# A change to a kernel

A Trainium2 kernel in Tile. Each change is traced through the code before it is run; then its result is given, and at the end why.

## The inputs

From the reference program:

~~~python
kernel_name = 'mk_adj_resnorm_d2_adj_512_1a5dda'
def setup_inputs(seed: int = 0):
    np.random.seed(seed)
    _w = jnp.asarray
    def _rec_inputs():
        import jax
        import jax.numpy as jnp
        _gk = jax.random.key(seed)
        x = 7.22e-05 + 1 * jax.random.normal(jax.random.fold_in(_gk, 1), (128, 128, 512), jnp.float32)
        _w = (1.0 + jnp.arange(128, dtype=jnp.float32)) ** -0.5
        _w = _w / _w.mean()
        _pij = jnp.clip(0.03125 * _w[:, None] * _w[None, :], 0.0, 1.0)
        _a = jax.random.uniform(jax.random.fold_in(_gk, 2), (128, 128, 128)) < _pij
        adj = _a.astype(jnp.int32)
        return x, adj
    x, adj = _rec_inputs()
    def _L0_gnn_setup():
        import jax, jax.numpy as jnp
        import numpy as np
        EMBED_DIM = 512
        N_HEADS = 8
        HEAD_DIM = EMBED_DIM // N_HEADS
        NEG_INF = -1000000000.0
        key = jax.random.key(seed)
        ks = jax.random.split(key, 10)
        bs, n_agents = (64, 256)
        inputs = jax.random.normal(ks[0], (bs, n_agents, EMBED_DIM), dtype=jnp.float32)
        adj = jax.random.randint(ks[1], (bs, n_agents, n_agents), 0, 2, dtype=jnp.int32)
        s = 1.0 / np.sqrt(EMBED_DIM)
        Wq = jax.random.normal(ks[2], (EMBED_DIM, EMBED_DIM), dtype=jnp.float32) * s
        Wk = jax.random.normal(ks[3], (EMBED_DIM, EMBED_DIM), dtype=jnp.float32) * s
        Wv = jax.random.normal(ks[4], (EMBED_DIM, EMBED_DIM), dtype=jnp.float32) * s
        Wo = jax.random.normal(ks[5], (EMBED_DIM, EMBED_DIM), dtype=jnp.float32) * s
        bq = jnp.zeros((EMBED_DIM,), jnp.float32)
        bk = jnp.zeros((EMBED_DIM,), jnp.float32)
        bv = jnp.zeros((EMBED_DIM,), jnp.float32)
        bo = jnp.zeros((EMBED_DIM,), jnp.float32)
        return {'inputs': inputs, 'adj': adj, 'Wq': Wq, 'bq': bq, 'Wk': Wk, 'bk': bk, 'Wv': Wv, 'bv': bv, 'Wo': Wo, 'bo': bo}
    _L0_gnn_all = _L0_gnn_setup()
    _L0_gnn_in = {k: v for k, v in _L0_gnn_all.items() if k in ('Wq', 'bq', 'Wk', 'bk', 'Wv', 'bv', 'Wo', 'bo', )}
    del _L0_gnn_all
    def _L1_gnn_setup():
        import jax, jax.numpy as jnp
        import numpy as np
        ALPHA = 0.2
        MASK_VAL = -1000000000.0
        key = jax.random.key(seed)
        k1, k2, k3, k4 = jax.random.split(key, 4)
        B, N, F_in, F_out = (8, 2048, 512, 512)
        h = jax.random.normal(k1, (B, N, F_in), dtype=jnp.float32)
        adj = jax.random.randint(k2, (B, N, N), 0, 2, dtype=jnp.int32)
        def xavier(k, shape, gain=1.414):
            fan_in, fan_out = (shape[0], shape[1])
            bound = gain * np.sqrt(6.0 / (fan_in + fan_out))
            return jax.random.uniform(k, shape, jnp.float32, -bound, bound)
        W = xavier(k3, (F_in, F_out))
        a = xavier(k4, (2 * F_out, 1))
        return {'h': h, 'adj': adj, 'W': W, 'a': a}
    _L1_gnn_all = _L1_gnn_setup()
    _L1_gnn_in = {k: v for k, v in _L1_gnn_all.items() if k in ('W', 'a', )}
    del _L1_gnn_all
    return {
        "x": x,
        "adj": adj,
        "L0_gnn_Wq": _L0_gnn_in["Wq"],
        "L0_gnn_bq": _L0_gnn_in["bq"],
        "L0_gnn_Wk": _L0_gnn_in["Wk"],
        "L0_gnn_bk": _L0_gnn_in["bk"],
        "L0_gnn_Wv": _L0_gnn_in["Wv"],
        "L0_gnn_bv": _L0_gnn_in["bv"],
        "L0_gnn_Wo": _L0_gnn_in["Wo"],
        "L0_gnn_bo": _L0_gnn_in["bo"],
        "L1_gnn_W": _L1_gnn_in["W"],
        "L1_gnn_a": _L1_gnn_in["a"],
    }
~~~

## The kernel

This version passes the check below.

~~~python
from contextlib import ExitStack
import concourse.bass as bass
import concourse.tile as tile
from concourse import mybir
from concourse.masks import make_identity
from concourse._compat import with_exitstack
F32 = mybir.dt.float32
I32 = mybir.dt.int32
AF = mybir.ActivationFunctionType
ALU = mybir.AluOpType
AX = mybir.AxisListType
N_BATCH = 128
@with_exitstack
def tile_two_graph_layers(ctx: ExitStack, tc: tile.TileContext, x, adj, wq, bq, wk, bk, wv, bv, wo, bo, w, a, out,
                          n_batch=N_BATCH):
    nc = tc.nc
    P = 128
    D = x.shape[2]
    NC = D // P
    H = 8
    DH = D // H
    G = 4
    NG = n_batch // G
    NEG = -1.0e9
    EPS = 1e-5
    ALPHA = 0.2
    const = ctx.enter_context(tc.tile_pool(name="const", bufs=1))
    two = ctx.enter_context(tc.tile_pool(name="two", bufs=2))
    small = ctx.enter_context(tc.tile_pool(name="small", bufs=4))
    ps_big = ctx.enter_context(tc.tile_pool(name="ps_big", bufs=2, space=bass.MemoryType.PSUM))
    ps = ctx.enter_context(tc.tile_pool(name="ps", bufs=4, space=bass.MemoryType.PSUM))
    X, ADJ, MASK, XT, QT, KT, V, PR, PRT, OT, X1, EI, EJ, AT, RI, ATT, ZT = ({} for _ in range(17))
    def load(g):
        X[g] = two.tile([P, G, D], F32, tag="x", name=f"x_{g}", bufs=4)
        ADJ[g] = two.tile([P, G, P], I32, tag="adj", name=f"adj_{g}", bufs=4)
        b0 = g * G
        nc.sync.dma_start(X[g], x[b0:b0 + G].rearrange("b n d -> n b d"))
        nc.sync.dma_start(ADJ[g], adj[b0:b0 + G].rearrange("b n m -> n b m"))
    load(0)
    ident = const.tile([P, P], F32, tag="ident", name="ident")
    make_identity(nc, ident)
    half = const.tile([P, 1], F32, tag="half", name="half")
    nc.gpsimd.memset(half, -0.5)
    def load_weight(src, name):
        t = const.tile([P, NC, D], F32, tag=name, name=name)
        nc.scalar.dma_start(t, src.rearrange("(c p) f -> p c f", p=P))
        return t
    def per_partition(src, name):
        t = const.tile([P, NC], F32, tag=name, name=name)
        nc.gpsimd.dma_start(t, src.rearrange("(c p) -> p c", p=P))
        return t
    def on_all_partitions(src, offset, name):
        t = const.tile([P, D], F32, tag=name, name=name)
        nc.gpsimd.dma_start(t, bass.AP(tensor=src.tensor, offset=src.offset + offset, ap=[[0, P], [1, D]]))
        return t
    wq_sb = load_weight(wq, "wq")
    wk_sb = load_weight(wk, "wk")
    wv_sb = load_weight(wv, "wv")
    wo_sb = load_weight(wo, "wo")
    w_sb = load_weight(w, "w")
    bq_sb = per_partition(bq, "bq")
    bk_sb = per_partition(bk, "bk")
    bv_bc = on_all_partitions(bv, 0, "bv")
    bo_bc = on_all_partitions(bo, 0, "bo")
    qscale = 1.0 / DH ** 0.5
    bqs = const.tile([P, NC], F32, tag="bqs", name="bqs")
    nc.vector.tensor_scalar_mul(bqs, bq_sb, qscale)
    wa_bc = []
    for s in range(2):
        a_bc = two.tile([P, D], F32, tag="o", name=f"a_bc{s}")
        nc.gpsimd.dma_start(a_bc, bass.AP(tensor=a.tensor, offset=a.offset + s * D, ap=[[0, P], [1, D]]))
        wa = const.tile([P, NC], F32, tag=f"wa{s}", name=f"wa{s}")
        for c in range(NC):
            scr = two.tile([P, D], F32, tag="y", name=f"wa_scr{s}_{c}")
            nc.vector.scalar_tensor_tensor(scr, w_sb[:, c, :], 1.0, a_bc, op0=ALU.mult, op1=ALU.mult,
                                           accum_out=wa[:, c:c + 1])
        rep = two.tile([P, NC, P], F32, tag="scr", name=f"wa_rep{s}")
        nc.vector.tensor_copy(rep, wa.unsqueeze(2).to_broadcast([P, NC, P]))
        p = ps.tile([P, NC, P], F32, tag="ps", name=f"pwa{s}")
        for c in range(NC):
            nc.tensor.transpose(p[:, c, :], rep[:, c, :], ident)
        t = const.tile([P, D], F32, tag=f"wa_bc{s}", name=f"wa_bc{s}")
        nc.vector.tensor_copy(t, p.rearrange("p c k -> p (c k)"))
        wa_bc.append(t)
    def layer_norm(dst, src, name):
        st = small.tile([P, nc.vector.BN_STATS_DIM], F32, tag="st", name=f"st_{name}")
        mv = small.tile([P, nc.vector.BN_AGGR_DIM], F32, tag="mv", name=f"mv_{name}")
        rstd = small.tile([P, 1], F32, tag="rstd", name=f"rstd_{name}")
        nc.vector.bn_stats(st, src)
        nc.vector.bn_aggr(mv, st)
        nc.gpsimd.tensor_scalar(rstd, mv[:, 1:2], EPS, None, op0=ALU.add)
        nc.gpsimd.tensor_tensor(rstd, rstd, half, op=ALU.pow)
        nc.vector.tensor_scalar(dst, src, mv[:, 0:1], rstd, op0=ALU.subtract, op1=ALU.mult)
    def x_transpose(b):
        g, i = divmod(b, G)
        if i == 0:
            MASK[g] = two.tile([P, G, P], I32, tag="mask", name=f"mask_{g}", bufs=3)
            nc.vector.tensor_scalar(MASK[g], ADJ[g], 0.0, None, op0=ALU.is_gt)
            XT[g] = two.tile([P, NC, G, P], F32, tag="xT", name=f"xT_{g}")
        p = ps.tile([P, NC, P], F32, tag="ps", name=f"pxT_{b}")
        for c in range(NC):
            nc.tensor.transpose(p[:, c, :], X[g][:, i, c * P:(c + 1) * P], ident)
        nc.vector.tensor_copy(XT[g][:, :, i, :], p)
    def heads_on_partitions(g, f, store, w_t, bias, scale, name):
        if f == 0:
            store[g] = two.tile([P, NC, G, P], F32, tag=name, name=f"{name}_{g}")
        p = ps.tile([P, G, P], F32, tag="ps", name=f"p{name}_{g}_{f}")
        for c in range(NC):
            nc.tensor.matmul(p, w_t[:, c, f * P:(f + 1) * P], XT[g][:, c, :, :],
                             start=(c == 0), stop=(c == NC - 1))
        nc.scalar.activation(store[g][:, f, :, :], p, AF.Identity, bias=bias[:, f:f + 1], scale=scale)
    def values(b):
        g, i = divmod(b, G)
        p = ps.tile([P, D], F32, tag="ps", name=f"pv_{b}")
        for c in range(NC):
            nc.tensor.matmul(p, XT[g][:, c, i, :], wv_sb[:, c, :], start=(c == 0), stop=(c == NC - 1))
        V[b] = two.tile([P, D], F32, tag="v", name=f"v_{b}", bufs=6)
        nc.vector.tensor_add(V[b], p, bv_bc)
    def attention_weights(b):
        g, i = divmod(b, G)
        s = ps_big.tile([P, 2, H // 2, P], F32, tag="big", name=f"s_{b}")
        for hp in range(H // 2):
            for j in range(2):
                r = slice(j * DH, (j + 1) * DH)
                nc.tensor.matmul(s[:, j, hp, :], QT[g][r, hp, i, :], KT[g][r, hp, i, :], start=True, stop=True)
        pr = two.tile([P, H, P], F32, tag="pr", name=f"pr_{b}")
        nc.gpsimd.memset(pr, NEG)
        nc.vector.copy_predicated(pr, MASK[g][:, i, :].unsqueeze(1).to_broadcast([P, H, P]),
                                  s.rearrange("p j h k -> p (j h) k"))
        nmax = small.tile([P, H], F32, tag="nmax", name=f"nmax_{b}")
        nc.vector.tensor_reduce(nmax, pr, AX.X, ALU.max, negate=True)
        tot = small.tile([P, H], F32, tag="tot", name=f"tot_{b}")
        for h in range(H):
            nc.scalar.activation(pr[:, h, :], pr[:, h, :], AF.Exp, bias=nmax[:, h:h + 1], scale=1.0,
                                 accum_out=tot[:, h:h + 1])
        nc.vector.reciprocal(tot, tot)
        nc.gpsimd.tensor_tensor(pr, pr, tot.unsqueeze(2).to_broadcast([P, H, P]), op=ALU.mult)
        PR[b] = pr
    def attention_weights_t(b):
        pr = PR.pop(b)
        pT = ps_big.tile([P, 2, H // 2, P], F32, tag="big", name=f"ppT_{b}")
        for j in range(2):
            for hp in range(H // 2):
                nc.tensor.transpose(pT[:, j, hp, :], pr[:, j * (H // 2) + hp, :], ident)
        PRT[b] = two.tile([P, 2, H // 2, P], F32, tag="prT", name=f"prT_{b}")
        nc.scalar.copy(PRT[b], pT)
    def attention_values(b):
        prT, v = PRT.pop(b), V.pop(b)
        po = ps.tile([P, H // 2, P], F32, tag="ps", name=f"po_{b}")
        for hp in range(H // 2):
            for j in range(2):
                h = 2 * hp + j
                nc.tensor.matmul(po[j * DH:(j + 1) * DH, hp, :], v[:, h * DH:(h + 1) * DH], prT[:, j, hp, :],
                                 start=True, stop=True)
        OT[b] = two.tile([P, H // 2, P], F32, tag="oT", name=f"oT_{b}")
        nc.scalar.copy(OT[b], po)
    def attention_output(b):
        g, i = divmod(b, G)
        oT = OT.pop(b)
        py = ps.tile([P, D], F32, tag="ps", name=f"py_{b}")
        for c in range(NC):
            nc.tensor.matmul(py, oT[:, c, :], wo_sb[:, c, :], start=(c == 0), stop=(c == NC - 1))
        o = two.tile([P, D], F32, tag="o", name=f"o_{b}")
        nc.vector.tensor_add(o, py, bo_bc)
        nc.vector.scalar_tensor_tensor(o, o, 0.0, X[g][:, i, :], op0=ALU.max, op1=ALU.add)
        X1[b] = two.tile([P, D], F32, tag="x1", name=f"x1_{b}", bufs=4)
        layer_norm(X1[b], o, f"0_{b}")
        for s, store in ((1, EJ), (0, EI)):
            store[b] = small.tile([P, 1], F32, tag=f"e{s}", name=f"e{s}_{b}")
            scr = two.tile([P, D], F32, tag="scr", name=f"scr{s}_{b}")
            nc.vector.scalar_tensor_tensor(scr, X1[b], 1.0, wa_bc[s], op0=ALU.mult, op1=ALU.mult,
                                           accum_out=store[b])
    def graph_weights(b):
        g, i = divmod(b, G)
        pj = ps.tile([P, P], F32, tag="ps", name=f"pj_{b}")
        nc.tensor.transpose(pj, EJ.pop(b).to_broadcast([P, P]), ident)
        e = two.tile([P, P], F32, tag="e", name=f"e_{b}")
        nc.vector.tensor_scalar(e, pj, EI.pop(b), None, op0=ALU.add)
        nc.vector.scalar_tensor_tensor(e, e, ALPHA, e, op0=ALU.mult, op1=ALU.max)
        at = two.tile([P, P], F32, tag="at", name=f"at_{b}")
        nc.gpsimd.memset(at, NEG)
        nc.vector.copy_predicated(at, ADJ[g][:, i, :], e)
        nmax = small.tile([P, 1], F32, tag="nmax1", name=f"nmax1_{b}")
        nc.vector.tensor_reduce(nmax, at, AX.X, ALU.max, negate=True)
        tot = small.tile([P, 1], F32, tag="tot1", name=f"tot1_{b}")
        nc.scalar.activation(at, at, AF.Exp, bias=nmax, scale=1.0, accum_out=tot)
        RI[b] = small.tile([P, 1], F32, tag="ri", name=f"ri_{b}")
        nc.vector.reciprocal(RI[b], tot)
        AT[b] = at
    def graph_weights_t(b):
        p = ps.tile([P, P], F32, tag="ps", name=f"pat_{b}")
        nc.tensor.transpose(p, AT.pop(b), ident)
        ATT[b] = two.tile([P, P], F32, tag="attT", name=f"attT_{b}")
        nc.vector.tensor_copy(ATT[b], p)
    def graph_mix(b):
        attT = ATT.pop(b)
        p = ps.tile([P, NC, P], F32, tag="ps", name=f"pz_{b}")
        for c in range(NC):
            nc.tensor.matmul(p[:, c, :], X1[b][:, c * P:(c + 1) * P], attT, start=True, stop=True)
        ZT[b] = two.tile([P, NC, P], F32, tag="zT", name=f"zT_{b}")
        nc.scalar.copy(ZT[b], p)
    def graph_output(b):
        zT = ZT.pop(b)
        p = ps.tile([P, D], F32, tag="ps", name=f"ph_{b}")
        for c in range(NC):
            nc.tensor.matmul(p, zT[:, c, :], w_sb[:, c, :], start=(c == 0), stop=(c == NC - 1))
        r = RI.pop(b)
        t = two.tile([P, D], F32, tag="t", name=f"t_{b}")
        nc.scalar.activation(t, p, AF.Exp, scale=r)
        nc.gpsimd.tensor_scalar(t, t, 1.0, -1.0, op0=ALU.min, op1=ALU.add)
        y = two.tile([P, D], F32, tag="y", name=f"y_{b}")
        nc.vector.scalar_tensor_tensor(y, p, r, t, op0=ALU.mult, op1=ALU.max)
        nc.gpsimd.tensor_tensor(y, y, X1.pop(b), op=ALU.add)
        layer_norm(y, y, f"1_{b}")
        nc.sync.dma_start(out[b], y)
    def slot(t):
        def at(stage, b):
            if 0 <= b < n_batch:
                stage(b)
        i = t % G
        g = t // G + 1
        projecting = 0 <= g < NG
        if i == 0 and 0 < g + 2 < NG:
            load(g + 2)
        at(attention_weights, t)
        at(attention_weights_t, t - 1)
        at(x_transpose, t + 2 * G)
        if projecting:
            heads_on_partitions(g, i, QT, wq_sb, bqs, qscale, "qT")
        at(graph_weights, t - 2)
        at(attention_values, t - 1)
        if projecting:
            heads_on_partitions(g, i, KT, wk_sb, bk_sb, 1.0, "kT")
        at(graph_weights_t, t - 2)
        at(attention_output, t - 1)
        at(graph_mix, t - 2)
        if projecting:
            values(t + G)
        at(graph_output, t - 2)
    with tc.manual_schedule(engines={mybir.EngineType.PE}):
        for t in range(-2 * G, n_batch + 2):
            slot(t)
_INS = ["x", "adj", "L0_gnn_Wq", "L0_gnn_bq", "L0_gnn_Wk", "L0_gnn_bk", "L0_gnn_Wv", "L0_gnn_bv", "L0_gnn_Wo",
        "L0_gnn_bo", "L1_gnn_W", "L1_gnn_a"]
def kernel(**inputs):
    import numpy as _np
    import concourse.bacc as _bacc
    from concourse.bass_utils import run_bass_kernel_spmd as _run
    nc = _bacc.Bacc("TRN2", target_bir_lowering=False, num_devices=1)
    arrays, args = {}, []
    for name in _INS:
        v = _np.ascontiguousarray(inputs[name])
        arrays[f"in_{name}_dram"] = v
        args.append(nc.dram_tensor(f"in_{name}_dram", v.shape, mybir.dt.from_np(v.dtype), kind="ExternalInput").ap())
    shape = arrays["in_x_dram"].shape
    args.append(nc.dram_tensor("out_0_dram", shape, F32, kind="ExternalOutput").ap())
    with tile.TileContext(nc) as tc:
        tile_two_graph_layers(tc, *args)
    r = _run(nc, [arrays], core_ids=[0])
    return r.results[0]["out_0_dram"]
~~~

## The check

Each version is built for the chip and then run in the instruction-level simulator with its race detector on. The run must end, and the outputs must be finite and agree with the reference within bounds. A version can fail by a data race, a semaphore race, a deadlock, NaN or inf, wrong values, a read of memory that it has not written, or a refusal by the build. The simulator fills memory that was never written with NaN and refuses most reads of bytes that still belong to an earlier tile. Tile gives a tile its slot at its first write; tiles of one tag take their slots in the order in which the code first writes them, while other ready work may be reordered; a deadlock over slots is found when the kernel is built.

## Change 1, to the kernel above

~~~diff
--- before.py
+++ after.py
@@ -34,16 +34,21 @@
         X[g] = two.tile([P, G, D], F32, tag="x", name=f"x_{g}", bufs=4)
         ADJ[g] = two.tile([P, G, P], I32, tag="adj", name=f"adj_{g}", bufs=4)
         b0 = g * G
-        nc.sync.dma_start(X[g], x[b0:b0 + G].rearrange("b n d -> n b d"))
+        if g == 0:
+            for i in range(G):
+                nc.sync.dma_start(X[g][:, i, :], x[i])
+        else:
+            nc.sync.dma_start(X[g], x[b0:b0 + G].rearrange("b n d -> n b d"))
         nc.sync.dma_start(ADJ[g], adj[b0:b0 + G].rearrange("b n m -> n b m"))
     load(0)
     ident = const.tile([P, P], F32, tag="ident", name="ident")
     make_identity(nc, ident)
     half = const.tile([P, 1], F32, tag="half", name="half")
     nc.gpsimd.memset(half, -0.5)
-    def load_weight(src, name):
+    def load_weight(src, name, queue):
         t = const.tile([P, NC, D], F32, tag=name, name=name)
-        nc.scalar.dma_start(t, src.rearrange("(c p) f -> p c f", p=P))
+        for c in range(NC):
+            queue.dma_start(t[:, c, :], src[c * P:(c + 1) * P, :])
         return t
     def per_partition(src, name):
         t = const.tile([P, NC], F32, tag=name, name=name)
@@ -53,11 +58,11 @@
         t = const.tile([P, D], F32, tag=name, name=name)
         nc.gpsimd.dma_start(t, bass.AP(tensor=src.tensor, offset=src.offset + offset, ap=[[0, P], [1, D]]))
         return t
-    wq_sb = load_weight(wq, "wq")
-    wk_sb = load_weight(wk, "wk")
-    wv_sb = load_weight(wv, "wv")
-    wo_sb = load_weight(wo, "wo")
-    w_sb = load_weight(w, "w")
+    wq_sb = load_weight(wq, "wq", nc.scalar)
+    wk_sb = load_weight(wk, "wk", nc.sync)
+    wv_sb = load_weight(wv, "wv", nc.scalar)
+    wo_sb = load_weight(wo, "wo", nc.sync)
+    w_sb = load_weight(w, "w", nc.sync)
     bq_sb = per_partition(bq, "bq")
     bk_sb = per_partition(bk, "bk")
     bv_bc = on_all_partitions(bv, 0, "bv")
@@ -65,23 +70,6 @@
     qscale = 1.0 / DH ** 0.5
     bqs = const.tile([P, NC], F32, tag="bqs", name="bqs")
     nc.vector.tensor_scalar_mul(bqs, bq_sb, qscale)
-    wa_bc = []
-    for s in range(2):
-        a_bc = two.tile([P, D], F32, tag="o", name=f"a_bc{s}")
-        nc.gpsimd.dma_start(a_bc, bass.AP(tensor=a.tensor, offset=a.offset + s * D, ap=[[0, P], [1, D]]))
-        wa = const.tile([P, NC], F32, tag=f"wa{s}", name=f"wa{s}")
-        for c in range(NC):
-            scr = two.tile([P, D], F32, tag="y", name=f"wa_scr{s}_{c}")
-            nc.vector.scalar_tensor_tensor(scr, w_sb[:, c, :], 1.0, a_bc, op0=ALU.mult, op1=ALU.mult,
-                                           accum_out=wa[:, c:c + 1])
-        rep = two.tile([P, NC, P], F32, tag="scr", name=f"wa_rep{s}")
-        nc.vector.tensor_copy(rep, wa.unsqueeze(2).to_broadcast([P, NC, P]))
-        p = ps.tile([P, NC, P], F32, tag="ps", name=f"pwa{s}")
-        for c in range(NC):
-            nc.tensor.transpose(p[:, c, :], rep[:, c, :], ident)
-        t = const.tile([P, D], F32, tag=f"wa_bc{s}", name=f"wa_bc{s}")
-        nc.vector.tensor_copy(t, p.rearrange("p c k -> p (c k)"))
-        wa_bc.append(t)
     def layer_norm(dst, src, name):
         st = small.tile([P, nc.vector.BN_STATS_DIM], F32, tag="st", name=f"st_{name}")
         mv = small.tile([P, nc.vector.BN_AGGR_DIM], F32, tag="mv", name=f"mv_{name}")
@@ -91,6 +79,24 @@
         nc.gpsimd.tensor_scalar(rstd, mv[:, 1:2], EPS, None, op0=ALU.add)
         nc.gpsimd.tensor_tensor(rstd, rstd, half, op=ALU.pow)
         nc.vector.tensor_scalar(dst, src, mv[:, 0:1], rstd, op0=ALU.subtract, op1=ALU.mult)
+    wa_bc = []
+    def fold_a_into_w():
+        for s in range(2):
+            a_bc = two.tile([P, D], F32, tag="o", name=f"a_bc{s}")
+            nc.gpsimd.dma_start(a_bc, bass.AP(tensor=a.tensor, offset=a.offset + s * D, ap=[[0, P], [1, D]]))
+            wa = const.tile([P, NC], F32, tag=f"wa{s}", name=f"wa{s}")
+            for c in range(NC):
+                scr = two.tile([P, D], F32, tag="y", name=f"wa_scr{s}_{c}")
+                nc.vector.scalar_tensor_tensor(scr, w_sb[:, c, :], 1.0, a_bc, op0=ALU.mult, op1=ALU.mult,
+                                               accum_out=wa[:, c:c + 1])
+            rep = two.tile([P, NC, P], F32, tag="scr", name=f"wa_rep{s}")
+            nc.vector.tensor_copy(rep, wa.unsqueeze(2).to_broadcast([P, NC, P]))
+            p = ps.tile([P, NC, P], F32, tag="ps", name=f"pwa{s}")
+            for c in range(NC):
+                nc.tensor.transpose(p[:, c, :], rep[:, c, :], ident)
+            t = const.tile([P, D], F32, tag=f"wa_bc{s}", name=f"wa_bc{s}")
+            nc.vector.tensor_copy(t, p.rearrange("p c k -> p (c k)"))
+            wa_bc.append(t)
     def x_transpose(b):
         g, i = divmod(b, G)
         if i == 0:
@@ -114,7 +120,7 @@
         p = ps.tile([P, D], F32, tag="ps", name=f"pv_{b}")
         for c in range(NC):
             nc.tensor.matmul(p, XT[g][:, c, i, :], wv_sb[:, c, :], start=(c == 0), stop=(c == NC - 1))
-        V[b] = two.tile([P, D], F32, tag="v", name=f"v_{b}", bufs=6)
+        V[b] = two.tile([P, D], F32, tag="v", name=f"v_{b}", bufs=3)
         nc.vector.tensor_add(V[b], p, bv_bc)
     def attention_weights(b):
         g, i = divmod(b, G)
@@ -222,23 +228,24 @@
         projecting = 0 <= g < NG
         if i == 0 and 0 < g + 2 < NG:
             load(g + 2)
+        at(graph_output, t - 3)
         at(attention_weights, t)
         at(attention_weights_t, t - 1)
         at(x_transpose, t + 2 * G)
+        at(graph_weights, t - 2)
         if projecting:
             heads_on_partitions(g, i, QT, wq_sb, bqs, qscale, "qT")
-        at(graph_weights, t - 2)
         at(attention_values, t - 1)
         if projecting:
             heads_on_partitions(g, i, KT, wk_sb, bk_sb, 1.0, "kT")
         at(graph_weights_t, t - 2)
         at(attention_output, t - 1)
         at(graph_mix, t - 2)
-        if projecting:
-            values(t + G)
-        at(graph_output, t - 2)
+        at(values, t)
     with tc.manual_schedule(engines={mybir.EngineType.PE}):
-        for t in range(-2 * G, n_batch + 2):
+        for t in range(-2 * G, n_batch + 3):
+            if t == -1:
+                fold_a_into_w()
             slot(t)
 _INS = ["x", "adj", "L0_gnn_Wq", "L0_gnn_bq", "L0_gnn_Wk", "L0_gnn_bk", "L0_gnn_Wv", "L0_gnn_bv", "L0_gnn_Wo",
         "L0_gnn_bo", "L1_gnn_W", "L1_gnn_a"]
~~~

### Trace

1. The diff, in order.
 - `load(0)`: four DMAs of `[P, D]`, one per batch element, into `X[0]` (tag "x", 4 slots). Other groups are unchanged.
 - `load_weight`: takes a queue and issues four chunk DMAs into `t[:, c, :]`. wq and wv go on scalar; wk, wo and w go on sync.
 - The `wa_bc` block becomes `fold_a_into_w()`, called at t == -1. It touches tags "o", "y", "scr", one "ps" tile per s, and the const tiles.
 - `V[b]`: tag "v" goes from 6 slots to 3.
 - `slot`: `graph_output` moves from t - 2 at the end to t - 3 at the front. `graph_weights` moves ahead of the Q projection. `values(t + G)` becomes `at(values, t)`.
 - The loop ends at n_batch + 3 instead of n_batch + 2.

2. Split x load. `X[g][:, i, :]` is `[128, 512]`, and `x[i]` is `[128, 512]`. i = 0..3 covers the whole tile, and for g = 0 the old source was `x[0:4]`, so the bytes are the same. The local `i` lives only inside `load`. This closes.

3. Weight chunks. The old rearrange `(c p) f -> p c f` puts row c*128 + p at `[p, c, :]`. The new source `src[c * P:(c + 1) * P, :]` puts row c*128 + p at the same place. D = 512 gives NC = 4, so all chunks are written. The consumers read through the tiles, whose dependencies Tile tracks. Plain fp32 copies on sync and scalar are legal for those queues. This closes.

4. Is `wa_bc` filled before it is read? Its reader is `attention_output(b)`, which runs at t - 1 = b, so first at t = 1. The fold is traced at t = -1 and appends s = 0, then s = 1. The readers index `wa_bc[s]` with s in (1, 0). The closure sees the same list. The "o" and "y" scratch tiles come before `o_0` (slot 1) and `y_0` (slot 3). The fold's PE transposes need `rep`, which depends on w and a only, so nothing later in PE order feeds them. This closes.

5. `graph_output` at t - 3. `ZT[b]` is written at slot b + 2 and read at the front of slot b + 3, before `graph_mix(b + 1)` later in that slot, so two "zT" slots hold. `X1[b]` is written at slot b + 1 and last read at b + 3; X1[b+1] and X1[b+2] exist by then and X1[b+3] comes at slot b + 4, which fits in 4 slots. `RI[b]` is written at slot b + 2 and read at b + 3, with 4 slots. The loop's last t is 130, giving graph_output(127), so every output is written. This closes.

6. V with 3 slots. `values(b)` runs at the end of slot b. `attention_values(b)` runs at slot b + 1, before `values(b + 1)`. About one V is live, so 3 slots suffice. The coverage 0..127 matches the old one. This closes for V itself.

7. What does the moved `values` read? `XT[g][:, c, i, :]` with g = b // 4. In the old code slot t read `XT[t//4 + 1]`. Now slot t reads `XT[t//4]`. The tile is made by
 `XT[g] = two.tile([P, NC, G, P], F32, tag="xT", ...)` in pool `two`, with bufs=2 and no override.
 `at(x_transpose, t + 2 * G)` creates XT[0] at t = -8, XT[1] at t = -4 and XT[2] at t = 0.
 In the old code the last reader of XT[0] was `values(3)` at t = -1, ahead of the first write of XT[2]. Now values(0), (1), (2), (3) stand at the ends of slots 0, 1, 2, 3.
 XT[1] is also live: at slots 0..3 `projecting` has g = 1, so both projections read XT[1], and `values(4..7)` reads it later still. XT[0], XT[1] and XT[2] therefore overlap, against two slots.

8. Does that become a stall that clears, or a cycle? The first write of XT[2] is `nc.vector.tensor_copy(XT[g][:, :, i, :], p)` for b = 8, in slot 0. It must wait until XT[0] is released, that is, until all its accessors have run, `values(3)` included. The vector copy alone does not stop PE, and other ready vector work can pass it. PE, however, is under `tc.manual_schedule(engines={mybir.EngineType.PE})`, so its instructions keep the written order. The question is whether PE can reach `values(3)` while the copy is pending.

9. PSUM slots of tag "ps" (4), by hand.
 - Slot 0: `pxT_8` takes one slot. Its only reader is the waiting copy, so it stays held. pqT_1_0, pkT_1_0 and pv_0 pass through the other three.
 - Slot 1: `pxT_9` is held too, since its copy also writes XT[2]. Two slots are free for pqT, po_0, pkT, py_0 and pv_1.
 - Slot 2: `pxT_10` is held. One slot is left; pj_0, pqT, po_1 and the rest can go through it one at a time at best.
 - Slot 3: `graph_output(0)` uses that slot for ph_0 and frees it. Then `pxT_11` takes it. All four "ps" slots now hold pxT_8..11.
 - Next in slot 3 on PE is `graph_weights(1)`, whose transpose writes `pj_1`, a fifth "ps" tile. It needs one of the four pxT tiles released. Each release needs its copy into XT[2], which needs XT[0] released, which needs `values(3)`. That matmul is behind pj_1 in PE order, and its own `pv_3` also needs a "ps" slot.

10. Could another path open the cycle? `ps_big` is a separate pool, so its two slots do not serve "ps". Could the pj_1 transpose be passed by values(3) on PE? The manual schedule excludes that, and "ps" tiles are first written in code order, so pv_3 comes after pj_1 in any case. If the four slots are handed out in strict rotation, the stall comes earlier: a tile after pxT_8 meets the held slot in slot 0 or 1. Either policy ends in the same cycle.

11. Remaining tags. MASK has 3 slots: MASK[2] is created at slot 0 while MASK[0] is read until slot 3 and MASK[1] until slot 7, which is three live. MASK[3] at slot 4 follows the last read of MASK[0]. QT and KT: QT[1] at slot 0 joins QT[0]; QT[2] at slot 4 comes after `attention_weights(3)`. X and ADJ have 4 slots: load(4) at slot 4 waits for ADJ[0], last read by graph_weights(3) at slot 5, and X[4] is needed only at slot 8. `prT`, `oT`, `at` and `attT` keep their old distances. No further fault appears.

12. Weighing. The moved accesses of steps 2 to 6 close. The reader `values(t)` stretches XT over three groups with two slots, and the four "ps" tiles then fill behind the blocked copies. The cycle is pj_1 → release of a pxT tile → copy into XT[2] → release of XT[0] → values(3) → PE order behind pj_1. It does not depend on timing. Tile tracks the slots, so no stale read or race is reached first; the forecast is a deadlock over slots, found when the kernel is built.

Verdict before the run: it deadlocks (chance of passing: 3 in 100).

### Result

The version deadlocked.

~~~text
DeadlockException: Deadlock detected!
Tile x_4_687 (needed by I-689, InstDMACopy from kernel.py::41) is waiting for a slot of tag 'x' of pool 'two' (bufs=4); all of that tag's slots are held by x_0_70, x_1_121, x_2_152, x_3_273.
Tile adj_4_688 (needed by I-690, InstDMACopy from kernel.py::42) is waiting for a slot of tag 'adj' of pool 'two' (bufs=4); all of that tag's slots are held by adj_0_71, adj_1_122, adj_2_153, adj_3_274.
Tile xT_2_304 (needed by I-310, InstTensorCopy from kernel.py::109) is waiting for a slot of tag 'xT' of pool 'two' (bufs=2); all of that tag's slots are held by xT_0_127, xT_1_158.
Tile at_3_903 (needed by I-904, InstMemset from kernel.py::187) is waiting for a slot of tag 'at' of pool 'two' (bufs=2); all of that tag's slots are held by at_1_614, at_2_761.
Tile pj_1_609 (needed by I-610, InstMatmult from kernel.py::182) is waiting for a slot of tag 'ps' of pool 'ps' (bufs=4); all of that tag's slots are held by pxT_10_463, pxT_11_603, pxT_8_305, pxT_9_368.
Tile pr_5_865 (needed by I-866, InstMemset from kernel.py::133) is waiting for a slot of tag 'pr' of pool 'two' (bufs=2); all of that tag's slots are held by pr_3_576, pr_4_720.
If the tiles on a line above must be live at the same time, raise bufs= for their tag or give some of them another tag.
  line 264, in kernel: with tile.TileContext(nc) as tc:
~~~

## Trying a fix

Step 9 found it: `pj_1` needs a fifth "ps" slot, while `pxT_8` to `pxT_11` wait for `xT_2`, whose two slots `xT_0` and `xT_1` hold. `at(values, t)` makes three groups live. A repair supplies a third xT slot, paid for in "v".

~~~diff
--- before.py
+++ after.py
@@ -103,5 +103,5 @@
             MASK[g] = two.tile([P, G, P], I32, tag="mask", name=f"mask_{g}", bufs=3)
             nc.vector.tensor_scalar(MASK[g], ADJ[g], 0.0, None, op0=ALU.is_gt)
-            XT[g] = two.tile([P, NC, G, P], F32, tag="xT", name=f"xT_{g}")
+            XT[g] = two.tile([P, NC, G, P], F32, tag="xT", name=f"xT_{g}", bufs=3)
         p = ps.tile([P, NC, P], F32, tag="ps", name=f"pxT_{b}")
         for c in range(NC):
@@ -121,5 +121,5 @@
         for c in range(NC):
             nc.tensor.matmul(p, XT[g][:, c, i, :], wv_sb[:, c, :], start=(c == 0), stop=(c == NC - 1))
-        V[b] = two.tile([P, D], F32, tag="v", name=f"v_{b}", bufs=3)
+        V[b] = two.tile([P, D], F32, tag="v", name=f"v_{b}", bufs=2)
         nc.vector.tensor_add(V[b], p, bv_bc)
     def attention_weights(b):
~~~

XT[3] starts in slot 4, after `values(3)`, so three xT slots suffice. The third costs 8 KiB per partition; with three "v" slots the total would be about 208.9 KiB. Two give about 206.9, the passing kernel's total. V[b-2] is last read in slot b-1, so two suffice. The x, adj, at and pr waits follow from the stalled PE. The remaining risk is a hidden fault in the moved `graph_output` or the fold. Chance of passing: 89 in 100.

The patched version passed the check.

The run confirms the cure for the check: a third "xT" slot ends the wait, and the late `values` stays. No second fault showed, though the patched version was not run on a chip. The run shows that the whole fits; it does not prove that three "v" slots would not, since neither hunk ran alone. One slot of the change's three for V is given up. The printed code shows no other tag to mend.

## Why change 1 failed

The rule comes from the code and the message: a slot is released only after the last use of its tile, so when a tag has more tiles between first write and last use than slots, the next first write waits. Such a wait may clear, as that of `load(4)` for ADJ[0] does in the patched version; it deadlocks when a use that it awaits is itself held up, directly or through other tags, by the waiting write, as `values(3)` is here. Before the change, `values(t + G)` protected the two "xT" slots: `values(3)` ran at t = -1, ahead of the first write of XT[2].

On a chip. The build stops while the instructions are being ordered, so no program exists and nothing reaches a chip.

The trace in hindsight. Steps 7 to 9 decided it. One detail of step 5 is false: X1[b+2] does not exist yet when `graph_output(b)` reads X1[b] at the front of slot b + 3, since `attention_output(b + 2)` writes it later in that slot. Fewer tiles are then live, so the count of four slots still closes. Step 10 left the slot policy open; the message settles it, since `pj_1` is the "ps" tile that waits and not an earlier one, so these slots are not handed out in strict rotation. The closures of steps 2 to 5 concern code that the patched version keeps, and that version passed. Step 6's count for V is borne out with room to spare: the patched version ran to the end with two slots at the late `values`.

To carry over. When a reader is moved later in a software-pipelined loop, count the live tiles of everything it reads, not only of what it writes, against `bufs`, then follow the blocked copies into the PSUM tag and the fixed PE order.
